# A change to a kernel

A Trainium2 kernel in Tile for eight cores. Each change is traced through the code before it is run; then its result is given, and at the end why.

## The inputs

From the reference program:

~~~python
kernel_name = 'mk_decoder_preln_d1_seqx_r4_003765'
~~~

The reference program's inputs, by name, type and shape, before any split over the cores:

~~~text
x: bfloat16 [4, 1024, 256]
ctx_2048: bfloat16 [4, 64, 512]
L0_attn_w_qkva: bfloat16 [256, 768]
L0_attn_gamma: bfloat16 [256]
L0_xattn_Wq: bfloat16 [256, 1024]
L0_xattn_Wkv: bfloat16 [512, 2048]
L0_xattn_null_kv: bfloat16 [2, 64]
L0_xattn_Wout: bfloat16 [1024, 256]
L0_xattn_ln_scale: bfloat16 [256]
L0_xattn_ln_bias: bfloat16 [256]
L0_ffn_w_gate: bfloat16 [1024, 256]
L0_ffn_w_up: bfloat16 [1024, 256]
L0_ffn_w_down: bfloat16 [256, 1024]
~~~

## The kernel

This version passes the check below. Parts that the changes do not touch are left out, as marked.

~~~python
import concourse.bass as bass
import concourse.tile as tile
from concourse import mybir
from concourse.libnrt import PhysicalAddress, get_dma_mask_from_physical, logical_to_physical_core_id
ALU = mybir.AluOpType
ACTF = mybir.ActivationFunctionType
AX = mybir.AxisListType
ET = mybir.EngineType
BF = mybir.dt.bfloat16
F32 = mybir.dt.float32
F16 = mybir.dt.float16
ALL = ("core_a", "core_b", "hbm")
# ... lines 13 to 22 left out
def _peers(arm):
    base = arm.logical - arm.logical % 8
    def to(rank):
        ph = logical_to_physical_core_id(base + rank, arm.pa.node_id)
# ... lines 27 to 29 left out
    def frm(rank):
        ph = logical_to_physical_core_id(base + rank, arm.pa.node_id)
# ... lines 32 to 35 left out
def kernel(tc, ins, outs):
    nc = tc.nc
    V, S, G, T = nc.vector, nc.scalar, nc.gpsimd, nc.tensor
# ... lines 39 to 48 left out
    ):
        def big(name, dt=F32, shape=None):
            return pp.tile(shape or [128, 1024], dt, name=name, tag="big", bufs=2)
        def sm(name, dt=F32, shape=None):
            return pp.tile(shape or [128, 512], dt, name=name, tag="sm", bufs=4)
        def ct(name, shape, dt):
            return cp.tile(shape, dt, name=name)
# ... lines 56 to 58 left out
        S.dma_start(out=xt[:, 4:8], in_=xsrc[:, 4:8])
# ... lines 60 to 62 left out
        S.dma_start(out=ctx[:], in_=AP("ctx_2048").rearrange("(b2 b) k c -> (b k) b2 c", b=2))
# ... lines 64 to 79 left out
        for h2 in range(2):
# ... lines 81 to 88 left out
        xo = ct("xo", [128, 4, 256], BF)
# ... lines 90 to 95 left out
        lnbb = ct("lnbb", [128, 256], BF)
# ... lines 97 to 103 left out
        ident = ct("ident", [128, 128], BF)
        G.affine_select(out=ident[:], in_=onesb[:], pattern=[[-1, 128]], compare_op=ALU.is_equal, fill=0.0, base=0, channel_multiplier=1)
# ... lines 106 to 110 left out
        m1536 = ct("m1536", [128, 1], F32)
# ... lines 112 to 121 left out
        idenh = ct("idenh", [128, 128], F16)
# ... lines 123 to 128 left out
        esel = ct("esel", [16, 8, 128], BF)
# ... lines 130 to 134 left out
        yT = ct("yT", [128, 2, 512], BF)
        avA = ct("avA", [128, 8, 260], BF)
        avV = ct("avV", [128, 8, 260], BF)
# ... lines 138 to 140 left out
        fw = ct("fw", [128, 8, 768], BF)
# ... lines 142 to 146 left out
        ) as cc:
            *s_y, s_avA, s_avV, s_ws, s_nb, s_fw, f0, f1_, f2_, f3_ = cc.sems
# ... lines 149 to 162 left out
            wos = ct("wos", [128, 1], F32)
            wom = ct("wom", [128, 1], F32)
            woc = ct("woc", [128, 256], BF)
# ... lines 166 to 170 left out
            with tc.manual_schedule(engines=ALLE):
                B = {}
                n_y = {}
# ... lines 174 to 178 left out
                def w0(n):
# ... lines 180 to 221 left out
                def gf():
                    G.tensor_copy(gamf[:], gam[:])
                def wg_(c, e):
                    if e == "ACT":
                        S.activation(wg[:, c], wqkva[:, c], ACTF.Copy, scale=gamf[:, c:c + 1])
                    elif e == "DVE":
                        V.tensor_scalar(wg[:, c], wqkva[:, c], gamf[:, c:c + 1], None, ALU.mult)
                    else:
                        G.tensor_scalar(wg[:, c], wqkva[:, c], gamf[:, c:c + 1], 1.0, ALU.mult, ALU.mult)
                def fj(h, g, n):
                    B["pj", h, g] = sm("pqkv")
                    fill(B["pj", h, g][:], n)
                def pj(h, g):
                    for c in range(2):
                        T.matmul(B["pj", h, g][:], lhsT=wg[:, c, g], rhs=xnT[:, h, c], start=(c == 0), stop=(c == 1))
                def sx(h):
                    S.activation(a_s[:, h], B["pj", h, 2][:], ACTF.Sigmoid)
                def sc(h):
                    V.tensor_tensor_scan(scn[:, h], a_s[:, h], B["pj", h, 1][:], scn[:, 0, 511:512] if h else 0.0, ALU.mult, ALU.add)
                def ys(h):
                    V.tensor_tensor(ysend[:, h], B["pj", h, 0][:], scn[:, h], ALU.mult)
                def yy(u):
                    inc = set()
                    for arm in tc.SwitchCoreId([ET.Pool], n=128):
                        rank, to, frm = _peers(arm)
                        hh = rank % 2
                        for tgt in (rank - hh, rank - hh + 1):
                            o = (tgt % 2) * 256
                            cc.remote_dma(yT[:, hh, u * 256:(u + 1) * 256], ysend[:, u, o:o + 256], remote_sem=s_y[u], **to(tgt))
                        inc.add(frm(rank) + frm(rank ^ 1))
                    n_y[u] = inc.pop()
                def pw():
                    B["pw"] = sm("pw", BF, [128, 2, 128])
                    for c in range(2):
                        T.transpose(B["pw"][:, c], wq[:, c], ident[:])
                def wT(e):
                    cpy(e)(wqT[:], B["pw"][:])
                def pc():
                    B["pc"] = big("pc", BF, [128, 4, 256])
                    for c in range(4):
                        for b2 in range(2):
                            T.transpose(B["pc"][:, c, b2 * 128:(b2 + 1) * 128], ctx[:, b2, c * 128:(c + 1) * 128], ident[:])
                def cT(e):
                    cpy(e)(ctxT[:], B["pc"][:])
                def pk(g):
                    if g == 0:
                        B["pk"] = big("pk", F32, [128, 2, 256])
                    for c in range(4):
                        T.matmul(B["pk"][:, g], lhsT=wkv[:, c, g], rhs=ctxT[:, c], start=(c == 0), stop=(c == 3))
                def kvev(g, e):
                    for h2 in range(2):
                        ps_ = slice(h2 * 64, h2 * 64 + 64)
                        dst, src, scl = kvb[g][ps_, :, h2, :], B["pk"][ps_, g].rearrange("p (b k) -> p b k", b=4), (0.125, 1.0)[g]
                        if e == "ACT":
                            S.activation(dst, src, ACTF.Copy, scale=scl)
                        else:
                            V.tensor_scalar(dst, src, scl, None, ALU.mult)
                def kb(e):
                    kvev(0, e)
                def vb(e):
                    kvev(1, e)
                def wos_(e):
                    if e == "ACT":
                        S.activation(jx[:], wo[:], ACTF.Copy, accum_out=wos[:])
                    else:
                        V.tensor_reduce(wos[:], wo[:], axis=AX.X, op=ALU.add)
                def wom_():
                    G.tensor_scalar(wom[:], wos[:], -1.0 / 256.0, None, ALU.mult)
                def woc_(e):
                    if e == "ACT":
                        S.activation(woc[:], wo[:], ACTF.Identity, bias=wom[:])
                    elif e == "DVE":
                        V.tensor_scalar(woc[:], wo[:], wom[:], None, ALU.add)
                    else:
                        G.tensor_scalar(woc[:], wo[:], wom[:], 1.0, ALU.add, ALU.mult)
                def nk():
                    for h2 in range(2):
                        ps_ = slice(h2 * 64, h2 * 64 + 64)
                        G.tensor_scalar(nkb[ps_, 0, h2:h2 + 1], nkv[ps_, 0:1], 0.125, None, ALU.mult)
                        G.tensor_copy(nkb[ps_, 1, h2:h2 + 1], nkv[ps_, 1:2])
                def fA(n):
                    B["pA"] = big("pA", F32, [128, 2, 4, 128])
                    fill(B["pA"][:, 0], n)
                def pA():
                    for c in range(2):
                        T.matmul(B["pA"][:, c], lhsT=wqT[:, c], rhs=kvb[0][:].rearrange("p b h k -> p (b h k)"), start=True, stop=True)
                def sA(e):
                    cpy(e)(sndA[:, :, 0, 0:256].rearrange("p b (c j) -> p c b j", c=2), B["pA"][:])
                def fV(n):
                    B["pV"] = big("pV", F32, [128, 4, 256])
                    fill(B["pV"][:, 0:2], n)
                def pV():
                    for b in range(4):
                        T.matmul(B["pV"][:, b], lhsT=kvb[1][:, b].rearrange("p h k -> p (h k)"), rhs=woc[:], start=True, stop=True)
                def sV(e):
                    cpy(e)(sndV[:, :, 0, 0:256], B["pV"][:])
                def pN():
                    B["pN"] = sm("pN", F32, [128, 2, 2])
                    for c in range(2):
                        T.matmul(B["pN"][:, c], lhsT=wqT[:, c], rhs=nkb[:, 0], start=True, stop=True)
                def pM():
                    B["pM"] = sm("pM", F32, [128, 2, 2])
                    for c in range(2):
                        T.matmul(B["pM"][:, c], lhsT=woc[:, c * 128:(c + 1) * 128], rhs=nkb[:, 1], start=True, stop=True)
                def nullcols(dst, src, e):
                    for hh in range(2):
                        cpy(e)(dst[:, :, hh, 256:260], src[:].rearrange("p a b -> p (a b)").unsqueeze(1).to_broadcast([128, 4, 4]))
                def sN(e):
                    nullcols(sndA, B["pN"], e)
                def sM(e):
                    nullcols(sndV, B["pM"], e)
                def dA(e):
                    cpy(e)(sndA[:, :, 1, 0:256], sndA[:, :, 0, 0:256])
                def dV(e):
                    cpy(e)(sndV[:, :, 1, 0:256], sndV[:, :, 0, 0:256])
                def avA_():
                    B["avA"] = cc.remote_dma_broadcast_einops(
                        avA[:], sndA[:].rearrange("p b h f -> p (b h) f"), remote_sem=s_avA, rearrange="R p S f -> S p R f"
                    )
                def avV_():
                    B["avV"] = cc.remote_dma_broadcast_einops(
                        avV[:], sndV[:].rearrange("p b h f -> p (b h) f"), remote_sem=s_avV, rearrange="R p S f -> S p R f"
                    )
                def wf_(m, e):
                    if e == "ACT":
                        S.activation(wfj[:], wf[:, m], ACTF.Abs, accum_out=wsum[:, m:m + 1])
                    else:
                        V.tensor_reduce(wsum[:, m:m + 1], wf[:, m], axis=AX.X, op=ALU.add, apply_absolute_value=True)
                def ws():
                    B["wsp"] = sm("wsp", F32, [128, 4])
                    T.matmul(B["wsp"][:], lhsT=ones[:], rhs=wsum[:], start=True, stop=True)
                def wt_():
                    V.tensor_copy(wst[:], B["wsp"][:])
                def wsx():
# ... lines 356 to 366 stand in the diff
                sqN = ct("sqN", [128, 4], BF)
                n3 = ct("n3", [128, 3], F32)
                P = ct("P", [128, 8, 512], BF)
                Pn = ct("Pn", [16, 512], BF)
                rT = ct("rT", [16, 512], BF)
                vwn = ct("vwn", [16, 256], BF)
                anul = ct("anul", [128, 2, 16], BF)
                nsel = ct("nsel", [128, 2, 16], BF)
                bad = ct("bad", [128, 1], mybir.dt.int32)
                mT = ct("mT", [16, 512], BF)
                wmean = ct("wmean", [128, 3], F32)
                nbad = ct("nbad", [128, 1], F32)
                wsc = ct("wsc", [128, 3], F32)
                th = ct("th", [128, 3, 256], F16)
                tb = ct("tb", [128, 3, 256], BF)
                fsnd = ct("fsnd", [128, 768], BF)
                x3 = ct("x3", [128, 4, 256], F32)
                gu = ct("gu", [128, 4, 2], F32)
                one = ct("none", [128, 1], F32)
                G.memset(one[:], -1.0)
                c4 = {k: ct("c_" + k, [128, 4], F32) for k in ("ssq", "r3", "sx", "nm", "mx", "s1", "vs", "r4", "am", "gd", "fl", "hm", "si", "s2", "dq")}
                H = [slice(0, 256), slice(256, 512)]
                got = {}
                def need(key, sem, inc, buf):
                    if key not in got:
                        got[key] = cc.wait_inc(sem, inc, acquire=[buf])
                def sl(k, t):
                    return c4[k][:, t:t + 1]
                def tk(t):
                    return slice(t * 128, (t + 1) * 128)
# ... lines 397 to 416 stand in the diff
                        S.activation(lv2[:, us], mv2[:, us, 1], ACTF.Ln, bias=eps5[:])
                    else:
                        V.tensor_scalar(lv2[:, us], mv2[:, us, 1], 1e-5, None, ALU.add)
                def rs(u, e):
                    us = slice(2 * u, 2 * u + 2)
                    if e == "ACT":
# ... lines 423 to 436 stand in the diff
                        for c in range(2):
                            T.transpose(d[:, c, i * 128:(i + 1) * 128], B["xn", 2 * u + i][:, c * 128:(c + 1) * 128], ident[:])
                def xT(u, e):
                    (S.copy if e == "ACT" else V.tensor_copy)(x2T[:, :, H[u]], B["px", u][:])
                def sqA_(e):
                    src = sndA[:, :, 0, 0:256].rearrange("p b (c j) -> p c b j", c=2)
                    dst = sqA[:].rearrange("p c (b j) -> p c b j", b=4)
                    sn = sndA[:, 0, 0, 256:260]
                    if e == "ACT":
                        S.activation(dst, src, ACTF.Square)
                        S.activation(sqN[:], sn, ACTF.Square)
                    else:
                        G.tensor_tensor(dst, src, src, ALU.mult)
                        G.tensor_tensor(sqN[:], sn, sn, ALU.mult)
                def pnr():
                    B["pnr"] = (sm("pnrm"), sm("pnr2", F32, [128, 2]))
                    for c in range(2):
                        T.matmul(B["pnr"][0][:], lhsT=onesb[:], rhs=sqA[:, c], start=(c == 0), stop=(c == 1))
                    for c in range(2):
                        T.matmul(B["pnr"][1][:], lhsT=onesb[:], rhs=sqN[:, 2 * c:2 * c + 2], start=(c == 0), stop=(c == 1))
                def n3_():
                    V.tensor_copy(n3[:, 1:3], B["pnr"][1][:])
                    V.tensor_reduce(n3[:, 0:1], B["pnr"][0][:], axis=AX.X, op=ALU.max)
                    V.tensor_reduce(nst[:], n3[:], axis=AX.X, op=ALU.max)
                def nbx():
                    B["nb"] = cc.remote_dma_broadcast_einops(nbg[:], nst[:], remote_sem=s_nb, repeat="R p f -> S p R f")
                def nbad_():
                    need("nb", s_nb, B["nb"], nbg[:])
                    V.tensor_reduce(nbad[:], nbg[:].rearrange("p r f -> p f r"), axis=AX.X, op=ALU.max)
                    V.tensor_scalar(bad[:], nbad[:], (SIM_SAFE / 16.0) ** 2, None, ALU.is_gt)
                def anul_():
                    need("avA", s_avA, B["avA"], avA[:])
                    for c in range(2):
                        V.tensor_copy(anul[:, c].rearrange("p (r n) -> p r n", r=8), avA[:, :, 256 + 2 * c:258 + 2 * c])
                def nsel_():
                    need("avV", s_avV, B["avV"], avV[:])
                    for o in range(2):
                        V.tensor_copy(nsel[:, o].rearrange("p (r n) -> p r n", r=8), avV[:, :, 256 + 2 * o:258 + 2 * o])
                def pa(u, r):
                    need("avA", s_avA, B["avA"], avA[:])
                    d = B["pa", u, r]
                    for i in range(4):
                        for c in range(2):
                            T.matmul(d[:, i], lhsT=avA[:, r * 4 + i, c * 128:(c + 1) * 128], rhs=x2T[:, c, H[u]], start=(c == 0), stop=(c == 1))
                def ex(u, r):
                    S.activation(P[:, r * 4:r * 4 + 4, H[u]], B["pa", u, r][:], ACTF.Exp)
                def pn(u):
                    d = B["pn", u] = sm("pnt", F32, [16, 256])
                    for c in range(2):
                        T.matmul(d[:], lhsT=anul[:, c], rhs=x2T[:, c, H[u]], start=(c == 0), stop=(c == 1))
                def en(u):
                    S.activation(Pn[:, H[u]], B["pn", u][:], ACTF.Exp)
                def pz(u, dst=None):
                    d = B["pz", u] = sm("pz", F32, [16, 256])[:] if dst is None else dst
                    for R in range(8):
                        T.matmul(d, lhsT=hsel[:, R], rhs=P[:, R, H[u]], start=(R == 0), stop=False)
                    T.matmul(d, lhsT=ident[0:16, 0:16], rhs=Pn[:, H[u]], start=False, stop=True)
                def lz(u):
                    B["lz", u] = wp.tile([16, 256], F32, name="lz", bufs=4)
                    S.activation(B["lz", u][:], B["pz", u], ACTF.Ln)
# ... lines 497 to 510 stand in the diff
                            for q in range(2):
                                for c in range(2):
                                    T.matmul(f2[:, q * 512:(q + 1) * 512], lhsT=x2T[:, c, tk(t)], rhs=avA[:, q * 4:q * 4 + 4, c * 128:(c + 1) * 128], start=(c == 0), stop=(c == 1))
# ... lines 514 to 535 stand in the diff
                    need("ws", s_ws, B["ws"], wsg[:])
                    V.tensor_reduce(wmean[:], wsg[:, :, 0:3].rearrange("p r f -> p f r"), axis=AX.X, op=ALU.add)
                    V.tensor_scalar(wmean[:], wmean[:], 1.0 / 262144.0, 1e-5, ALU.mult, ALU.max)
                    V.reciprocal(wsc[:], wmean[:])
                def th_(m):
                    V.tensor_scalar(th[:, m], wf[:, m], wsc[:, m:m + 1], 1536.0, ALU.mult, ALU.add)
                def tha():
                    V.tensor_scalar(th[:], th[:], -1536.0, 1.0, ALU.add, ALU.min)
                def tb_():
                    V.tensor_scalar(tb[:], th[:], -1.0, None, ALU.max)
                def pvn():
                    B["pvn"] = sm("pvn", BF, [16, 256])
                    for o in range(2):
                        T.transpose(B["pvn"][:, o * 128:(o + 1) * 128], nsel[:, o], ident[:])
                def vwn_(e):
                    (S.copy if e == "ACT" else V.tensor_copy)(vwn[:], B["pvn"][:])
                def pt():
                    B["pt"] = sm("pt", BF, [128, 768])
                    for m in range(3):
                        for c in range(2):
                            o = (m * 2 + c) * 128
                            T.transpose(B["pt"][:, o:o + 128], tb[:, m, c * 128:(c + 1) * 128], ident[:])
                def fsnd_(e):
                    (S.copy if e == "ACT" else V.tensor_copy)(fsnd[:], B["pt"][:])
                def fw_():
                    B["fw"] = cc.remote_dma_broadcast_einops(fw[:], fsnd[:], remote_sem=s_fw, repeat="R p f -> S p R f")
                def tbl():
                    S.preload_act_table_set("silu_and_others")
                def pb(t):
                    d = B["pb", t]
                    for R in range(8):
                        T.matmul(d[:, R], lhsT=esel[:, R], rhs=rT[:, tk(t)], start=True, stop=True)
                def ev(t, e):
                    if e == "ACT":
                        B["ev", t] = wp.tile([128, 8, 128], BF, name="pbs", bufs=4)
                        S.copy(B["ev", t][:], B["pb", t][:])
                def mu(t, e):
                    V.tensor_tensor(P[:, :, tk(t)], P[:, :, tk(t)], B["ev" if ("ev", t) in B else "pb", t][:], ALU.mult)
                def po(t):
                    need("avV", s_avV, B["avV"], avV[:])
                    d = B["po", t]
                    for R in range(8):
                        T.matmul(d[:], lhsT=P[:, R, tk(t)], rhs=avV[:, R, 0:256], start=(R == 0), stop=False)
                    T.matmul(d[:], lhsT=Pn[:, tk(t)], rhs=vwn[:], start=False, stop=True)
                def jk(t):
                    S.activation(wt("jk", BF)[:], B["po", t][:], ACTF.Square, accum_out=sl("ssq", t))
                def sq(t):
                    G.tensor_scalar(sl("ssq", t), sl("ssq", t), 1.0 / 256.0, 1e-6, ALU.mult, ALU.add)
                def r3(t):
                    G.tensor_tensor(sl("r3", t), sl("ssq", t), nh[:, 0:1], ALU.pow)
                def t1(t):
                    B["t1", t] = wt("t1", F32)
                    V.scalar_tensor_tensor(B["t1", t][:], B["po", t][:], sl("r3", t), lnsb[:], ALU.mult, ALU.mult)
                def x3_(t):
                    V.tensor_tensor_reduce(x3[:, t], B["t1", t][:], x2b[:, t], 1.0, 0.0, ALU.add, ALU.add, sl("sx", t))
                def nm(t):
                    V.tensor_scalar(sl("nm", t), sl("sx", t), -1.0 / 256.0, None, ALU.mult)
                def xc(t):
                    B["xc", t] = wt("xc", F32)
                    S.activation(B["xc", t][:], x3[:, t], ACTF.Identity, bias=sl("nm", t))
                def mx(t):
                    V.tensor_reduce(sl("mx", t), B["xc", t][:], axis=AX.X, op=ALU.max, apply_absolute_value=True)
                def s1(t):
                    V.tensor_scalar(sl("s1", t), sl("mx", t), 1.0 / 127.0, Q4_FLOOR / 127.0, ALU.mult, ALU.max)
                def rc(t):
                    V.reciprocal(sl("s1", t), sl("s1", t))
                def xi(t, e):
                    B["xi", t] = wt("xi", F16)
                    (V if e == "DVE" else G).tensor_scalar(B["xi", t][:], B["xc", t][:], sl("s1", t), 1536.0, ALU.mult, ALU.add)
                def pi(t):
                    d = B["pi", t] = sm("pxi", F16, [128, 2, 128])
                    for c in range(2):
                        T.transpose(d[:, c], B["xi", t][:, c * 128:(c + 1) * 128], idenh[:])
                def iT(t, e):
                    d = B["iT", t] = wp.tile([128, 2, 128], BF, name="xiT", bufs=4)
                    if e == "ACT":
                        S.activation(d[:], B["pi", t][:], ACTF.Identity, bias=m1536[:])
                    else:
                        V.tensor_scalar(d[:], B["pi", t][:], -1536.0, None, ALU.add)
                def vj(t):
                    S.activation(wt("jk", BF)[:], B["xc", t][:], ACTF.Square, accum_out=sl("vs", t))
                def vs(t):
                    G.tensor_scalar(sl("vs", t), sl("vs", t), 1.0 / 256.0, 1e-5, ALU.mult, ALU.add)
                def r4(t):
                    G.tensor_tensor(sl("r4", t), sl("vs", t), nh[:, 0:1], ALU.pow)
                def am(t):
                    G.tensor_scalar(sl("am", t), sl("mx", t), sl("r4", t), 1e-5, ALU.mult, ALU.max)
                def gu_(t):
                    G.tensor_scalar(gu[:, t], wmean[:, 0:2], sl("am", t), 1.0 / 127.0, ALU.mult, ALU.mult)
                def gd(t):
                    G.tensor_scalar(sl("gd", t), gu[:, t, 1:2], wmean[:, 2:3], None, ALU.mult)
                def fl(t):
                    G.tensor_scalar(sl("fl", t), gu[:, t, 1:2], 127.0 / 1e-5, None, ALU.mult)
                def fp(t):
                    G.tensor_tensor(sl("fl", t), sl("fl", t), one[:], ALU.pow)
                def up(t, m):
                    need("fw", s_fw, B["fw"], fw[:])
                    d = B["gg" if m == 0 else "uu", t]
                    for q in range(2):
                        for c in range(2):
                            o = m * 256 + c * 128
                            T.matmul(d[:, q * 512:(q + 1) * 512], lhsT=B["iT", t][:, c], rhs=fw[:, q * 4:q * 4 + 4, o:o + 128], start=(c == 0), stop=(c == 1))
                def gg(t):
                    up(t, 0)
# ... lines 640 to 650 stand in the diff
                    V.tensor_scalar(sl("si", t), sl("hm", t), 1.0 / 127.0, sl("fl", t), ALU.mult, ALU.max)
                def s2(t):
                    V.reciprocal(sl("s2", t), sl("si", t))
                def dq(t):
                    V.tensor_scalar(sl("dq", t), sl("si", t), sl("gd", t), None, ALU.mult)
                def hi(t, e):
                    B["hi", t] = wt("hi", F16, 1024)
                    if e == "DVE":
# ... lines 659 to 664 stand in the diff
                        T.transpose(d[:, R], B["hi", t][:, R * 128:(R + 1) * 128], idenh[:])
                def hT(t, e):
                    d = B["hT", t] = wp.tile([128, 8, 128], BF, name="hiT", bufs=4)
                    if e == "ACT":
                        S.activation(d[:], B["ph", t][:], ACTF.Identity, bias=m1536[:])
                    else:
                        V.tensor_scalar(d[:], B["ph", t][:], -1536.0, None, ALU.add)
                def pd(t):
                    d = B["pd", t]
                    for R in range(8):
# ... lines 675 to 680 stand in the diff
                def fb(t, n):
                    B["pb", t] = big("pb", F32, [128, 8, 128])
                    fill(B["pb", t][:, 0:4], n)
                def fo(t, n):
                    B["po", t] = sm("po", F32, [128, 256])
                    fill(B["po", t][:], n, 256)
                def fg(t, n):
                    B["gg", t] = big("pgu")
                    fill(B["gg", t][:, 0:512], n)
                def fu(t, n):
                    B["uu", t] = big("pgu")
                    fill(B["uu", t][:, 0:512], n)
                def fd(t, n):
                    B["pd", t] = sm("pd", F32, [128, 256])
                    fill(B["pd", t][:], n, 256)
                fns = dict(
                    w0=w0, st=st, ga=ga, tv=tv_, q1=q1, ng=ng_, xa=xa, pq=pq, xe=xe, gf=gf, wg=wg_, fj=fj, pj=pj, sx=sx, sc=sc,
# ... lines 698 to 740 stand in the diff
                        k = 2 if name[:2] in ("pa", "ex", "pq", "xe", "fj", "pj", "fa") else 1
                        base, idx = name[:-k], tuple(int(c) for c in name[-k:])
                    if base in fillers:
                        fns[base](*idx, alt.get(name, 0))
                    else:
                        fns[base](*idx, *((alt[name],) if name in alt else ()))
            ov = out.rearrange("b (u h i p) d -> p u i b h d", p=128, i=2, h=2)
            for arm in tc.SwitchCoreId([ET.Pool, ET.SP], n=128):
                rank, to, frm = _peers(arm)
                if rank != 0:
                    for t in (0, 1, 2, 3):
                        cc.remote_dma(fin[:, t, rank], fin[:, t, 0], remote_sem=s_fin[t], **to(0))
                else:
                    cc.wait_entry_barrier(synchronizes=[])
                    for t in (0, 1, 2, 3):
                        cc.wait_inc(s_fin[t], sum(frm(r) for r in range(1, 8)), acquire=[fin[:, t]])
                        for hh in range(2):
                            nc.sync.dma_start(
                                out=ov[:, t // 2, t % 2, :, hh], in_=fin[:, t].rearrange("p (b h) d -> p h b d", b=4)[:, hh]
                            )
~~~

## The check

Each version is built for the chip and then run in the instruction-level simulator with its race detector on. The run must end, and the outputs must be finite and agree with the reference within bounds. A version can fail by a data race, a semaphore race, a deadlock, NaN or inf, wrong values, a read of memory that it has not written, or a refusal by the build. The simulator fills memory that was never written with NaN and refuses most reads of bytes that still belong to an earlier tile. Tile gives a tile its slot at its first write; tiles of one tag take their slots in the order in which the code first writes them, while other ready work may be reordered; a deadlock over slots is found when the kernel is built.

## Change 1, to the kernel above

~~~diff
--- before.py
+++ after.py
@@ -356,11 +356,9 @@
                     B["ws"] = cc.remote_dma_broadcast_einops(wsg[:], wst[:], remote_sem=s_ws, repeat="R p f -> S p R f")
                 def tbe():
                     S.preload_act_table_set("natural_log_exp_and_others")
-                x2 = ct("x2", [128, 4, 256], F32)
                 x2b = ct("x2b", [128, 4, 256], F32)
                 mv2 = ct("mv2", [128, 4, 2], F32)
                 r2 = ct("r2", [128, 4], F32)
-                nm2 = ct("nm2", [128, 4], F32)
                 lv2 = ct("lv2", [128, 4], F32)
                 x2T = ct("x2T", [128, 2, 512], BF)
                 sqA = ct("sqA", [128, 2, 512], BF)
@@ -397,20 +395,20 @@
                 def wt(name, dt, n=256, bufs=4):
                     return wp.tile([128, n], dt, name=name, bufs=bufs)
                 def py(u):
-                    need("y%d" % u, s_y[u], n_y[u], yT[:, :, H[u]])
-                    d = B["py", u] = sm("py", BF, [128, 2, 256])
+                    d = B["py", u] = sm("py", F32, [128, 2, 256])
                     for i in range(2):
+                        T.matmul(d[:, i], lhsT=ident[:], rhs=xo[:, 2 * u + i], start=True, stop=False)
                         for c in range(2):
-                            T.transpose(d[:, i, c * 128:(c + 1) * 128], yT[:, c, tk(2 * u + i)], ident[:])
-                def x2_(t):
-                    V.tensor_tensor(x2[:, t], B["py", t // 2][:, t % 2], xo[:, t], ALU.add)
+                            T.matmul(d[:, i, c * 128:(c + 1) * 128], lhsT=yT[:, c, tk(2 * u + i)], rhs=ident[:], start=False, stop=(c == 1))
+                def x2(t):
+                    return B["py", t // 2][:, t % 2]
                 def bn(t):
                     B["bn", t] = wp.tile([128, 6], F32, name="st2", bufs=4)
-                    V.bn_stats(B["bn", t][:], x2[:, t])
+                    V.bn_stats(B["bn", t][:], x2(t))
                 def ag(t):
                     V.bn_aggr(mv2[:, t], B["bn", t][:])
                 def x2b_(t):
-                    G.tensor_tensor(x2b[:, t], x2[:, t], lnbb[:], ALU.add)
+                    V.tensor_tensor(x2b[:, t], x2(t), lnbb[:], ALU.add)
                 def ln(u, e):
                     us = slice(2 * u, 2 * u + 2)
                     if e == "ACT":
@@ -423,14 +421,9 @@
                         S.activation(r2[:, us], lv2[:, us], ACTF.Exp, scale=-0.5)
                     else:
                         G.tensor_tensor(r2[:, us], lv2[:, us], nh[:, 0:2], ALU.pow)
-                def n2(u):
-                    G.tensor_scalar(nm2[:, 2 * u:2 * u + 2], mv2[:, 2 * u:2 * u + 2, 0], -1.0, None, ALU.mult)
-                def xn_(t, e):
+                def xn_(t):
                     B["xn", t] = wt("x2n", BF)
-                    if e == "Pool":
-                        G.tensor_scalar(B["xn", t][:], x2[:, t], nm2[:, t:t + 1], r2[:, t:t + 1], ALU.add, ALU.mult)
-                        return
-                    V.tensor_scalar(B["xn", t][:], x2[:, t], mv2[:, t, 0:1], r2[:, t:t + 1], ALU.subtract, ALU.mult)
+                    V.tensor_scalar(B["xn", t][:], x2(t), mv2[:, t, 0:1], r2[:, t:t + 1], ALU.subtract, ALU.mult)
                 def px(u):
                     d = B["px", u] = sm("px2", BF, [128, 2, 256])
                     for i in range(2):
@@ -497,14 +490,12 @@
                 def rT_(u):
                     S.activation(rT[:, H[u]], B["lz", u][:], ACTF.Exp, scale=-1.0)
                 def if_(u):
-                    if "cond" not in B:
-                        B["cond"] = nc.values_load(bad[0:1, 0:1], engines=[ET.PE, ET.DVE, ET.Activation], min_val=0, max_val=1)
-                    with tc.If(B["cond"] != 0, preferred_fallthrough_block=False):
-                        pmT = sm("pmT", BF, [16, 256])
+                    bad_r = nc.values_load(bad[0:1, 0:1], engines=[ET.PE, ET.DVE, ET.Activation], min_val=0, max_val=1)
+                    with tc.If(bad_r != 0, preferred_fallthrough_block=False):
+                        pmT = sm("pmT", BF, [16, 512])
                         f1 = sm("f1", F32, [128, 512])
                         f2 = big("f2", F32, [128, 1024])
-                        for i in range(2):
-                            t = 2 * u + i
+                        for t in range(4):
                             nmx = wp.tile([128, 16], F32, name="nmx")
                             for c in range(2):
                                 T.matmul(f1[:, 0:16], lhsT=x2T[:, c, tk(t)], rhs=anul[:, c], start=(c == 0), stop=(c == 1))
@@ -514,22 +505,23 @@
                             V.tensor_reduce(nmx[:], f2[:].rearrange("p (h k) -> p h k", h=16), axis=AX.X, op=ALU.max, negate=True)
                             nmb = wp.tile([128, 16], BF, name="nmb")
                             V.scalar_tensor_tensor(nmb[:], f1[:, 0:16], -1.0, nmx[:], ALU.mult, ALU.min)
-                            T.transpose(pmT[:, i * 128:(i + 1) * 128], nmb[:], ident[:])
-                        V.tensor_copy(mT[:, H[u]], pmT[:])
-                        for c in range(2):
-                            T.matmul(f1[0:16, 0:256], lhsT=anul[:, c], rhs=x2T[:, c, H[u]], start=(c == 0), stop=False)
-                        T.matmul(f1[0:16, 0:256], lhsT=ident[0:16, 0:16], rhs=mT[:, H[u]], start=False, stop=True)
-                        S.activation(Pn[:, H[u]], f1[0:16, 0:256], ACTF.Exp)
-                        for r in range(2):
-                            for i in range(4):
-                                d = f2[:, i * 256:(i + 1) * 256]
-                                for c in range(2):
-                                    T.matmul(d, lhsT=avA[:, r * 4 + i, c * 128:(c + 1) * 128], rhs=x2T[:, c, H[u]], start=(c == 0), stop=False)
-                                T.matmul(d, lhsT=esel[:, r * 4 + i], rhs=mT[:, H[u]], start=False, stop=True)
-                            S.activation(P[:, r * 4:r * 4 + 4, H[u]], f2[:].rearrange("p (r t) -> p r t", r=4), ACTF.Exp)
-                        pz(u, f1[0:16, 0:256])
-                        lz(u)
-                        rT_(u)
+                            T.transpose(pmT[:, tk(t)], nmb[:], ident[:])
+                        V.tensor_copy(mT[:], pmT[:])
+                        for u in range(2):
+                            for c in range(2):
+                                T.matmul(f1[0:16, 0:256], lhsT=anul[:, c], rhs=x2T[:, c, H[u]], start=(c == 0), stop=False)
+                            T.matmul(f1[0:16, 0:256], lhsT=ident[0:16, 0:16], rhs=mT[:, H[u]], start=False, stop=True)
+                            S.activation(Pn[:, H[u]], f1[0:16, 0:256], ACTF.Exp)
+                            for r in range(2):
+                                for i in range(4):
+                                    d = f2[:, i * 256:(i + 1) * 256]
+                                    for c in range(2):
+                                        T.matmul(d, lhsT=avA[:, r * 4 + i, c * 128:(c + 1) * 128], rhs=x2T[:, c, H[u]], start=(c == 0), stop=False)
+                                    T.matmul(d, lhsT=esel[:, r * 4 + i], rhs=mT[:, H[u]], start=False, stop=True)
+                                S.activation(P[:, r * 4:r * 4 + 4, H[u]], f2[:].rearrange("p (r t) -> p r t", r=4), ACTF.Exp)
+                        pz(0, f1[0:16, 0:256])
+                        lz(0)
+                        rT_(0)
                 def pm(u):
                     V.tensor_tensor(Pn[:, H[u]], Pn[:, H[u]], rT[:, H[u]], ALU.mult)
                 def wm():
@@ -640,11 +632,15 @@
                 def uu(t):
                     up(t, 1)
                 def sg(t):
-                    B["sg", t] = wt("sg", F32, 1024, 3)
+                    B["sg", t] = wt("sgb", BF, 1024, 3) if alt["eu%d" % t] == "ACT" else wt("sg", F32, 1024, 3)
                     S.activation(B["sg", t][:], B["gg", t][:], ACTF.Silu, scale=gu[:, t, 0:1])
-                def h(t):
+                def eu(t, e):
+                    if e == "ACT":
+                        B["eu", t] = wt("ub", BF, 1024, 3)
+                        S.copy(B["eu", t][:], B["uu", t][:])
+                def h(t, e):
                     B["h", t] = wt("h", BF, 1024)
-                    V.tensor_tensor(B["h", t][:], B["sg", t][:], B["uu", t][:], ALU.mult)
+                    V.tensor_tensor(B["h", t][:], B["sg", t][:], B["eu" if ("eu", t) in B else "uu", t][:], ALU.mult)
                 def hm(t):
                     V.tensor_reduce(sl("hm", t), B["h", t][:], axis=AX.X, op=ALU.max, apply_absolute_value=True)
                 def si(t):
@@ -659,6 +655,26 @@
                         V.tensor_scalar(B["hi", t][:], B["h", t][:], sl("s2", t), 1536.0, ALU.mult, ALU.add)
                     else:
                         S.activation(B["hi", t][:], B["h", t][:], ACTF.Copy, scale=sl("s2", t), bias=1536.0)
+                def hj(j, e):
+                    B["hj", j] = wt("hj", F16, 512, 2)
+                    src = B["h", 3][:, j * 512:(j + 1) * 512]
+                    if e == "DVE":
+                        V.tensor_scalar(B["hj", j][:], src, sl("s2", 3), 1536.0, ALU.mult, ALU.add)
+                    else:
+                        S.activation(B["hj", j][:], src, ACTF.Copy, scale=sl("s2", 3), bias=1536.0)
+                def pf(j):
+                    d = B["pf", j] = sm("ph", F16, [128, 4, 128])
+                    for i in range(4):
+                        T.transpose(d[:, i], B["hj", j][:, i * 128:(i + 1) * 128], idenh[:])
+                def hU(j, e):
+                    d = B["hU", j] = wp.tile([128, 4, 128], BF, name="hiU", bufs=2)
+                    if e == "ACT":
+                        S.activation(d[:], B["pf", j][:], ACTF.Identity, bias=m1536[:])
+                    else:
+                        V.tensor_scalar(d[:], B["pf", j][:], -1536.0, None, ALU.add)
+                def pe(j):
+                    for i in range(4):
+                        T.matmul(B["pd", 3][:], lhsT=B["hU", j][:, i], rhs=fw[:, j * 4 + i, 512:768], start=(j == 0 and i == 0), stop=(j == 1 and i == 3))
                 def ph(t):
                     d = B["ph", t] = sm("ph", F16, [128, 8, 128])
                     for R in range(8):
@@ -675,6 +691,20 @@
                         T.matmul(d[:], lhsT=B["hT", t][:, R], rhs=fw[:, R, 512:768], start=(R == 0), stop=(R == 7))
                 def re_(t):
                     V.scalar_tensor_tensor(fin[:, t, 0], B["pd", t][:], sl("dq", t), x3[:, t], ALU.mult, ALU.add)
+                alt = {
+                    "cT": "ACT", "dA": "Pool", "dV": "Pool", "eu0": "DVE", "eu1": "ACT", "eu2": "DVE", "eu3": "ACT", "ev0": "DVE",
+                    "ev1": "DVE", "ev2": "ACT", "ev3": "ACT", "fA": 6, "fa01": 1, "fd1": 4, "fd2": 1, "fg2": 2, "fo1": 1, "fo3": 3,
+                    "fsnd": "ACT", "ga0": "DVE", "ga1": "DVE", "ga2": "DVE", "ga3": "ACT", "ga4": "DVE", "ga5": "DVE", "ga6": "ACT",
+                    "ga7": "DVE", "h0": "DVE", "h1": "DVE", "h2": "DVE", "h3": "DVE", "hT0": "ACT", "hT1": "ACT", "hT2": "ACT",
+                    "hU0": "DVE", "hU1": "ACT", "hi0": "ACT", "hi1": "DVE", "hi2": "DVE", "hj0": "ACT", "hj1": "DVE", "iT0": "DVE",
+                    "iT1": "DVE", "iT2": "DVE", "iT3": "ACT", "kb": "ACT", "ln0": "ACT", "ln1": "ACT", "mu0": "DVE", "mu1": "DVE",
+                    "mu2": "DVE", "mu3": "DVE", "rs0": "ACT", "rs1": "ACT", "sA": "ACT", "sM": "ACT", "sN": "ACT", "sV": "ACT",
+                    "sqA": "ACT", "st0": "DVE", "st1": "DVE", "st2": "DVE", "st3": "ACT", "st4": "DVE", "st5": "DVE", "st6": "ACT",
+                    "st7": "DVE", "vb": "ACT", "vwn": "ACT", "w0": 8, "wT": "ACT", "wf0": "ACT", "wf1": "ACT", "wf2": "ACT",
+                    "wg0": "ACT", "wg1": "ACT", "woc": "Pool", "wos": "ACT", "xT0": "ACT", "xT1": "DVE", "xa0": "DVE", "xa1": "DVE",
+                    "xa2": "DVE", "xa3": "DVE", "xa4": "DVE", "xa5": "DVE", "xa6": "DVE", "xa7": "DVE", "xe00": "DVE",
+                    "xe01": "DVE", "xe10": "DVE", "xe11": "DVE", "xi0": "DVE", "xi1": "Pool", "xi2": "Pool", "xi3": "DVE",
+                }
                 def fa(u, r, n):
                     B["pa", u, r] = big("pst", F32, [128, 4, 256])
                     fill(B["pa", u, r][:, 0:2], n)
@@ -698,43 +728,29 @@
                     ys=ys, yy=yy, pw=pw, wT=wT, pc=pc, cT=cT, pk=pk, kb=kb, vb=vb, wos=wos_, wom=wom_, woc=woc_, nk=nk, fA=fA, pA=pA,
                     sA=sA, fV=fV, pV=pV, sV=sV, pN=pN, sN=sN, dA=dA, dV=dV, avA=avA_, avV=avV_, pM=pM, sM=sM, wf=wf_, ws=ws, wt=wt_, wsx=wsx, tbe=tbe,
                     fa=fa, fb=fb, fo=fo, fg=fg, fu=fu, fd=fd,
-                    py=py, x2_=x2_, bn=bn, ag=ag, x2b=x2b_, ln=ln, rs=rs, xn=xn_, px=px, xT=xT, sqA=sqA_, pnr=pnr, n3=n3_, nbx=nbx,
+                    py=py, bn=bn, ag=ag, x2b=x2b_, ln=ln, rs=rs, xn=xn_, px=px, xT=xT, sqA=sqA_, pnr=pnr, n3=n3_, nbx=nbx,
                     nbad=nbad_, anul=anul_, nsel=nsel_, pa=pa, ex=ex, pn=pn, en=en, pz=pz, lz=lz, rT=rT_, pm=pm, wm=wm, th=th_,
-                    tha=tha, tb=tb_, pvn=pvn, vwn=vwn_, pt=pt, fsnd=fsnd_, fw=fw_, tbl=tbl, pb=pb, ev=ev, mu=mu, n2=n2, po=po, jk=jk, sq=sq, r3=r3,
+                    tha=tha, tb=tb_, pvn=pvn, vwn=vwn_, pt=pt, fsnd=fsnd_, fw=fw_, tbl=tbl, pb=pb, ev=ev, mu=mu, po=po, jk=jk, sq=sq, r3=r3,
                     t1=t1, x3=x3_, nm=nm, xc=xc, mx=mx, s1=s1, rc=rc, xi=xi, pi=pi, iT=iT, vj=vj, vs=vs, r4=r4, am=am, gu=gu_, gd=gd,
-                    fl=fl, fp=fp, gg=gg, sg=sg, uu=uu, h=h, hm=hm, si=si, s2=s2, dq=dq, hi=hi, ph=ph, hT=hT, pd=pd, re=re_,
+                    fl=fl, fp=fp, gg=gg, sg=sg, uu=uu, eu=eu, h=h, hm=hm, si=si, s2=s2, dq=dq, hj=hj, pf=pf, hU=hU, pe=pe, hi=hi, ph=ph, hT=hT, pd=pd, re=re_,
                 )
                 fns["if"] = if_
                 fillers = ("fj", "fA", "fV", "fa", "fb", "fo", "fg", "fu", "fd")
                 order = (
-                    "w0 st3 st2 st0 gf st1 st6 ga3 ga1 ga0 ga2 tv0 st5 st7 ga5 q10 ga6 ga7 pc st4 xa1 ga4 tv1 fA xa0 pw pq00 q11 xa2 "
-                    "cT xa3 wT wg1 pq01 q12 wg0 fj02 xe01 xa5 xe00 pk0 pk1 q13 xa4 xa7 xa6 pq10 nk pq11 xe11 pj02 kb fj01 wos wf0 sx0 "
-                    "vb pj01 xe10 fj12 sc0 fj00 pj12 wf1 wom woc sx1 fj11 pj00 ys0 pj11 fj10 sc1 yy0 pM pj10 tbe sM pN pA ng0 sA sN "
-                    "ys1 sqA py0 x2_0 yy1 x2_1 py1 bn0 bn1 fV ag0 ag1 ln0 dA rs0 x2_2 x2_3 avA n20 pV wf2 xn1 fa00 xn0 bn3 px0 bn2 "
-                    "ag2 sV pnr ag3 ln1 rs1 xT0 ws xn3 x2b3 pa00 anul fa01 dV x2b1 xn2 px1 ex00 n3 pa01 pn0 wt avV xT1 nsel wsx ex01 "
-                    "pn1 fa10 wm th1 pa10 en0 en1 nbx nbad ex10 x2b0 fa11 pa11 pz0 ex11 th2 th0 lz0 rT0 if0 fb0 x2b2 pz1 tha pb0 fb1 "
-                    "tb lz1 pvn pm0 ev0 pt rT1 fo0 mu0 fsnd pb1 ev1 mu1 fw vwn po0 if1 fo1 jk0 sq0 fb2 pb2 fb3 r30 t10 po1 x30 pm1 "
-                    "ev2 fo3 pb3 nm0 ng1 mu2 xc0 mx0 jk1 fo2 sq1 tbl ev3 po2 s10 rc0 r31 jk2 mu3 t11 x31 xi0 fg0 vj0 sq2 r32 pi0 iT0 "
-                    "nm1 po3 vs0 t12 xc1 r40 x32 am0 jk3 nm2 mx1 s11 rc1 sq3 fu0 gg0 gu0 xc2 mx2 r33 n21 uu0 vj1 t13 xi1 sg0 s12 x33 "
-                    "pi1 iT1 vs1 vj2 r41 am1 rc2 ng2 nm3 h0 xc3 mx3 xi2 gu1 fl0 fg1 fp0 hm0 s13 gg1 pi2 si0 rc3 vs2 vj3 sg1 fu1 r42 "
-                    "xi3 am2 s20 iT2 fl1 gu2 uu1 fg2 h1 gg2 hm1 hi0 pi3 vs3 fu2 fp1 gd0 sg2 r43 uu2 fl2 gd2 ph0 fg3 am3 dq0 iT3 fd0 "
-                    "hT0 h2 fp2 gg3 si1 fu3 s21 gu3 hm2 uu3 pd0 si2 sg3 s22 hi1 ng3 h3 ph1 hi2 fl3 fp3 hT1 ph2 fd1 re0 hm3 gd1 si3 "
-                    "hT2 gd3 s23 fd3 hi3 pd1 ph3 fd2 pd2 dq2 dq1 re1 hT3 re2 pd3 dq3 re3 "
+                    "st3 st1 w0 st2 st0 gf pc ga2 fA ga0 ga3 ga1 st7 tv0 st6 st5 st4 ga6 q10 ga5 ga7 ga4 xa0 tv1 xa1 cT q11 wg1 pq00 "
+                    "pw q12 xa2 xa3 fj02 pq01 ng2 wT wg0 xa5 pk0 xa4 pq10 pk1 xe00 q13 wos ng0 xe01 pj02 xa7 wf0 fj01 fj00 wom kb xa6 "
+                    "woc sx0 pq11 wf1 xe11 xe10 pj01 pj00 fj12 fj11 sc0 pj12 pj11 wf2 vb sx1 ng3 ys0 nk fj10 sc1 pA pj10 ys1 yy0 pN "
+                    "sA py0 yy1 bn0 bn1 ws wt dA tbe ag0 sN fV ag1 pM sM fa01 ln0 py1 rs0 x2b1 x2b0 sqA avA xn0 pV xn1 bn3 px0 xT0 "
+                    "bn2 pnr pa01 ag3 ag2 ln1 rs1 x2b3 x2b2 anul xn3 sV dV xn2 px1 n3 fa00 xT1 avV pa00 ng1 ex01 wsx pn0 pn1 wm fa10 "
+                    "th1 ex00 nbx en0 pa10 fa11 nbad en1 pa11 ex10 th2 nsel pz0 th0 ex11 tha lz0 rT0 tb if0 fb0 pz1 pb0 lz1 pm0 fb1 "
+                    "ev0 pvn vwn rT1 pt mu0 pb1 fo0 ev1 pm1 fo2 fsnd mu1 fo3 fb2 po0 tbl fw jk0 pb2 fb3 fo1 sq0 r30 pb3 ev2 t10 po1 "
+                    "mu2 x30 ev3 jk1 sq1 po2 nm0 mu3 xc0 fg0 mx0 fu0 r31 po3 vj0 jk2 vs0 t11 s10 sq2 rc0 r32 x31 xi0 r40 jk3 nm1 xc1 "
+                    "pi0 sq3 t12 am0 r33 iT0 x32 gu0 vj1 mx1 vs1 nm2 t13 gg0 r41 s11 rc1 xi1 xc2 sg0 mx2 x33 fl0 am1 gd0 uu0 gu1 vj2 "
+                    "s12 pi1 rc2 vs2 eu0 nm3 iT1 fl1 xc3 h0 mx3 hm0 vj3 xi2 r42 s13 fg1 vs3 gg1 fu1 fp0 uu1 sg1 si0 pi2 eu1 iT2 rc3 "
+                    "am2 dq0 s20 gd1 gu2 r43 fl2 fg2 hi0 fp1 xi3 h1 gg2 am3 pi3 gd2 gu3 fd0 fu2 hm1 uu2 sg2 iT3 ph0 eu2 fl3 hT0 fu3 "
+                    "si1 gd3 h2 uu3 fp3 fp2 fg3 s21 hm2 eu3 dq1 gg3 si2 sg3 hi1 pd0 s22 hi2 ph1 hT1 fd1 re0 ph2 h3 hm3 si3 fd2 fd3 "
+                    "dq2 s23 dq3 pd1 hT2 hj0 re1 pd2 pf0 hj1 hU0 pf1 re2 pe0 hU1 pe1 re3 "
                 ).split()
-                alt = {
-                    "cT": "ACT", "dA": "Pool", "dV": "Pool", "ev0": "DVE", "ev1": "DVE", "ev2": "ACT", "ev3": "DVE", "fA": 1,
-                    "fa00": 1, "fd3": 1, "fj10": 1, "fj12": 1, "fo0": 1, "fo1": 2, "fo3": 1, "fsnd": "DVE", "fu1": 1, "ga0": "ACT",
-                    "ga1": "DVE", "ga2": "DVE", "ga3": "DVE", "ga4": "ACT", "ga5": "DVE", "ga6": "DVE", "ga7": "DVE", "hT0": "ACT",
-                    "hT1": "ACT", "hT2": "ACT", "hT3": "DVE", "hi0": "ACT", "hi1": "ACT", "hi2": "ACT", "hi3": "DVE", "iT0": "ACT",
-                    "iT1": "ACT", "iT2": "ACT", "iT3": "ACT", "kb": "ACT", "ln0": "ACT", "ln1": "ACT", "mu0": "DVE", "mu1": "DVE",
-                    "mu2": "DVE", "mu3": "DVE", "rs0": "ACT", "rs1": "ACT", "sA": "ACT", "sM": "ACT", "sN": "ACT", "sV": "ACT",
-                    "sqA": "ACT", "st0": "ACT", "st1": "DVE", "st2": "DVE", "st3": "DVE", "st4": "ACT", "st5": "DVE", "st6": "DVE",
-                    "st7": "DVE", "vb": "ACT", "vwn": "ACT", "w0": 9, "wT": "ACT", "wf0": "DVE", "wf1": "ACT", "wf2": "ACT",
-                    "wg0": "ACT", "wg1": "DVE", "woc": "Pool", "wos": "ACT", "xT0": "DVE", "xT1": "DVE", "xa0": "DVE", "xa1": "DVE",
-                    "xa2": "DVE", "xa3": "DVE", "xa4": "DVE", "xa5": "DVE", "xa6": "DVE", "xa7": "DVE", "xe00": "ACT",
-                    "xe01": "ACT", "xe10": "DVE", "xe11": "DVE", "xi0": "Pool", "xi1": "Pool", "xi2": "Pool", "xi3": "Pool",
-                    "xn0": "DVE", "xn1": "Pool", "xn2": "DVE", "xn3": "DVE",
-                }
                 for name in order:
                     base, idx = name, ()
                     if name not in fns:
~~~

### Trace

1. Hunks in order.
   - Hunk 1 drops the SBUF tiles `x2` (F32 [128,4,256]) and `nm2`.
   - Hunk 2 rewrites `py` as fp32 matmuls into an `sm` tile. It deletes `need("y%d" ...)`, turns `x2` into a view of PSUM, and moves `x2b_` from Pool to DVE.
   - Hunk 3 drops `n2` and the Pool arm of `xn_`.
   - Hunks 4 and 5 give `if_` one block for all four token tiles, with `pmT` [16,512] and a full `mT`.
   - Hunk 6 adds `eu` and new tags `sgb` and `ub`. `h` takes an engine argument.
   - Hunk 7 adds `hj`, `pf`, `hU` and `pe` for tile 3, split in halves.
   - Hunk 8 moves and changes `alt`.
   - Hunk 9 replaces `fns`, `order` and the filler counts.

2. `py`, operands. `lhsT=ident[:], rhs=xo[:, 2 * u + i]` gives xo (128x256). `lhsT=yT[:, c, tk(2 * u + i)], rhs=ident[:]` gives the transpose of a 128x128 block in columns c*128 to c*128+127. All operands are bf16 in SBUF, and the output is fp32 PSUM. The tile is 2*256*4 = 2048 bytes, which is one bank, so the sum y + xo is formed correctly.

3. `py`, accumulation bits. For i=0, `start=True` covers columns 0..255, then c=0 adds into 0..127 and c=1 into 128..255. For i=1, `start=True` clears the whole bank's bits, as the Trainium skill's PSUM page states. By then i=0 has received all three of its matmuls, and clearing bits leaves data intact. For c=0 `stop` is False, but the same page says last_mm has no effect. The arithmetic closes.

4. `py`, who writes yT. Question: what orders the PE read after the bytes arrive?
   - The writer is `cc.remote_dma(yT[:, hh, u * 256:(u + 1) * 256], ysend[...], remote_sem=s_y[u], **to(tgt))`, issued by this core and its peer into each target.
   - The increment goes to `s_y[u]`, and the expected count is `n_y[u] = inc.pop()`.
   - The only printed wait on that semaphore was `need("y%d" % u, s_y[u], n_y[u], yT[:, :, H[u]])`, a `cc.wait_inc` with `acquire=[buf]`. The diff removes it.
   - The new `py` begins directly with `d = B["py", u] = sm("py", F32, [128, 2, 256])`.
   - A search of the printed remainder finds `need` calls for nb, avA, avV, ws and fw, and none for y0 or y1. `n_y` is still filled but no longer read.

5. `py`, could another order cover it? For u=0 the order is `yy0 pN sA py0`. Before `py0`, PE runs `pN`, which waits for `wqT` and `nkb`, both local. `xo` and `ident` are local as well.
   - `yy0` is issued by Pool, and its local source is `ysend`. That could order a local reader after issue at most, never after a peer's data has landed.
   - Half of yT[:, :, 0:256] comes from the core `rank ^ 1`, whose progress nothing here observes.
   - The DMA page says the ordering an author has is the completion semaphore, and here nothing waits on it.
   - For u=1 the order is `yy1 bn0 ... py1`. The intervening work is local DVE, ACT and PE work; its only remote item is the send of `wsx`, which comes later anyway. The later waits on avA sit after `py1` in PE order: `pa01` follows `px0`.
   - The suspicion stands. PE reads of yT race with the incoming remote writes for both u.

6. Reads of the py bank. `bn`, `x2b_` and `xn_` all run on DVE, each with one PSUM tensor input; `lnbb` is in SBUF. The last readers are `xn0 xn1` for py0, ahead of `px0`. With four `sm` slots the run is pN, py0, wsp, pM, py1, px0. `sN` frees pN and `wt` frees wsp before py1 needs a slot, and px0 comes after the readers of py0. `pnr` takes two slots after `xT0`, while py1 holds one. `px1` takes the fourth after `xn2`. This closes.

7. `if_`. `if0` now rewrites both halves of P and Pn. `ex00 ex01 ex10 ex11 en0 en1` all stand before `if0` in `order`, so the block overwrites finished values. `pz1 lz1 rT1` follow it and use the new P. The block redoes `pz(0)`, `lz(0)` and `rT_(0)`. `pmT` is 512*2 = 1024 bytes, within a bank. `mT` is [16,512] and written whole before `mT[:, H[u]]` is read. `nbad` precedes `if0`. No fault.

8. `big` slots (two). `fA` takes one early, next to pc. `cT` frees pc, pk takes that slot, and `vb` frees it before `fV`. `fa01` follows `sA`; `fa00` follows `sV`. `fa10` follows `ex01` and `fa11` follows `ex00`. `f2` comes after `ex11`, with both slots released. The tag of `pq` is in left-out lines, so its share cannot be counted.

9. `eu`, `sg`, `h`. For t=1 and t=3, `alt["eu%d" % t] == "ACT"`, so `sgb` and `ub` are bf16 and `eu` precedes `h` in `order` (`eu1 ... h1`, `eu3 ... h3`). For t=0 and t=2, `h` reads uu from PSUM as before. `alt` is bound before the dispatch loop calls any of these. Names such as `eu0`, `hj0` and `pe1` parse with k=1.

10. Tile 3 tail. `hj(j)` reads h columns j*512 to j*512+511, `pf` makes four 128-blocks, and `pe(j)` uses `fw[:, j * 4 + i, 512:768]`, R = 0..7 in all. Start falls at j=0,i=0 and stop at j=1,i=3. `fd3` allocates pd3 before `pe0`, and between the two matmul halves no other group uses that bank. `hT2` frees ph2 and `re1` frees pd1 before `pf0`, so live tiles stay at four or fewer. `hU1` precedes `pe1`, and `re3` is last. This closes.

11. Weighing. One fault is found: the deleted acquire on `s_y[u]`. It is present on every schedule, because no printed line orders a peer's write of yT with the PE read. An early read could also see NaN-filled bytes, making a never-written read or a NaN the alternative label. The primary defect, though, is two unordered accesses to yT, which the race detector is there to report. The forecast is a data race between the remote write into yT and the matmuls of `py0`.

Verdict before the run: it fails with a data race (chance of passing: 4 in 100).

### Result

The version read memory that it had not written, or went out of bounds.

~~~text
concourse.bass_interp.WorkerFailure: Worker process crashed during simulation: 1 (exit code 1), 2 (exit code 1), 3 (exit code 1), 4 (exit code 1), 5 (exit code 1), 6 (exit code 1), 7 (exit code 1), 8 (exit code 1)
Worker 1 raised RuntimeError: Attempt to read data for sbuf tensor yT_183 (id: 33) accessed memory that's uninitialized
(The other workers' errors are in this exception's `raised`, and on stderr.)
~~~

## Trying a fix

Steps 4 and 5 found this fault: with the `need` on `s_y[u]` gone from `py`, PE reads `yT` before any remote write lands. Worker 1's message names `yT_183`, id 33, as uninitialized, the alternative label of step 11. The acquire must return for both u.

~~~diff
--- before.py
+++ after.py
@@ -396,4 +396,5 @@
                     return wp.tile([128, n], dt, name=name, bufs=bufs)
                 def py(u):
+                    need("y%d" % u, s_y[u], n_y[u], yT[:, :, H[u]])
                     d = B["py", u] = sm("py", F32, [128, 2, 256])
                     for i in range(2):
~~~

The declaration makes the later reads of `yT[:, :, H[u]]` wait for the full `n_y[u]`, from this core and its peer. `yy0` and `yy1` precede `py0` and `py1`, so both counts exist, and every peer sends before its own PE waits. No tile is added. The remaining risk is a wrong value or a race in the later `if_` or tile 3 code, which the early crash could hide. The failing version was already built, so a slot deadlock is unlikely. Chance of passing: 90 in 100.

The patched version passed the check.

The pass confirms that restoring the acquire removes the refused read, and the check reported no second fault, in the tile 3 tail or elsewhere. The `if_` block runs only where `bad` is not 0, and nothing shown tells whether this run entered it, so the pass alone does not clear that block. It cures the fault for both u and keeps the whole change apart from that one deletion. "before any remote write lands" says too much: the message shows only that the bytes of the refused read were unwritten.

## Why change 1 failed

The rule is that of `cc.wait_inc`: it declares the count and makes this core's later accesses of the acquired buffer wait for it. Before the change, the `need` call in `py` gave the reads of `yT` that order. The Trainium skill's DMA page agrees that the completion semaphore is the ordering available. Without it, PE on a chip could multiply stale bytes.

The trace in hindsight. Steps 4 and 5 found the cause; step 11 chose the wrong label. It says "An early read could also see NaN-filled bytes, making a never-written read or a NaN the alternative label", then ranks the race first without asking which check the early read meets. The printed code pointed to it: `yT = ct("yT", [128, 2, 512], BF)` has no other printed writer than the incoming pushes, and `py0` follows `yy0` with only two entries, `pN` and `sA`, between them. Here a matmul read that runs before a peer's transfer lands finds bytes never written, and the stated check refuses that read on the spot. NaN was also not a likely label, since the refusal comes before arithmetic.

Step 5's "waits for `wqT` and `nkb`, both local" holds. Its account of the work between `yy1` and `py1` does not: `dA` there runs on Pool by `alt`, not on DVE, ACT or PE, and `wsx`, named as the only remote item, stands after `py1` in `order`, so no remote item of `order` lies between them. That slip does not change the conclusion. Step 6's bank count is about slots only and does not touch the fault. Step 3 is right that clearing bits leaves finished data, and the patched version passed with that accumulation unchanged.

To carry over. When a rewrite of a consumer drops a `cc.wait_inc` with `acquire=` on a buffer filled only by remote pushes, look for another declaration on that semaphore, with that buffer in its `acquire=`, ahead of the read. If there is none, nothing else writes the buffer first, and the read, a matmul operand as here, can run before the push lands, expect a read of unwritten memory before a race report.
